# DLRM CIN tower: one concatenated table gathered with fields on partitions, embeddings turned on the tensor engine, pair products as a 2×2 grid of loaded factors

A Trainium2 kernel in raw Bass, reviewed for correctness before it was run.

## The reference

~~~python
import numpy as np
import jax
import jax.numpy as jnp
def _softmax(x, axis=-1):
    return jax.nn.softmax(x, axis=axis)
def _gelu(x):
    return jax.nn.gelu(x, approximate=True)
def _silu(x):
    return jax.nn.silu(x)
def _sigmoid(x):
    return jax.nn.sigmoid(x)
def _layernorm(x, axis=-1, eps=1e-05):
    m = jnp.mean(x, axis=axis, keepdims=True)
    v = jnp.var(x, axis=axis, keepdims=True)
    return (x - m) / jnp.sqrt(v + eps)
def _scatter_add(tgt, idx, src, axis=0):
    return tgt.at[idx].add(src)
def _segment_sum(src, seg, n):
    return jax.ops.segment_sum(src, seg, n)
kernel_name = 'mk_dlrm_tower_d1_rec_r8_a10dfa'
def setup_inputs(seed: int=0):
    np.random.seed(seed)
    _w = jnp.asarray
    def _rec_inputs():
        import jax
        import jax.numpy as jnp
        _tk = jax.random.key(seed)
        dense_ctx = jax.random.normal(jax.random.fold_in(_tk, 190), (1024, 16), jnp.float32)
        ids = jnp.stack([jax.random.randint(jax.random.fold_in(_tk, 200 + f), (1024,), 0, v, jnp.int32) for f, v in enumerate([12500, 125000, 125000, 12500, 1250, 125000, 1250, 1000, 1000, 12500, 1000, 1000, 12500, 1250, 1000, 1250, 1000, 125000, 1250, 1250, 125000, 1000, 125000, 1250, 1000, 12500, 1000, 1250, 1250, 1250, 1250, 125000])], axis=1)
        tbl_0 = 0.05 * jax.random.normal(jax.random.fold_in(_tk, 500 + 0), (12500, 32), jnp.float32)
        tbl_1 = 0.05 * jax.random.normal(jax.random.fold_in(_tk, 500 + 1), (125000, 32), jnp.float32)
        tbl_2 = 0.05 * jax.random.normal(jax.random.fold_in(_tk, 500 + 2), (125000, 32), jnp.float32)
        tbl_3 = 0.05 * jax.random.normal(jax.random.fold_in(_tk, 500 + 3), (12500, 32), jnp.float32)
        tbl_4 = 0.05 * jax.random.normal(jax.random.fold_in(_tk, 500 + 4), (1250, 32), jnp.float32)
        tbl_5 = 0.05 * jax.random.normal(jax.random.fold_in(_tk, 500 + 5), (125000, 32), jnp.float32)
        tbl_6 = 0.05 * jax.random.normal(jax.random.fold_in(_tk, 500 + 6), (1250, 32), jnp.float32)
        tbl_7 = 0.05 * jax.random.normal(jax.random.fold_in(_tk, 500 + 7), (1000, 32), jnp.float32)
        tbl_8 = 0.05 * jax.random.normal(jax.random.fold_in(_tk, 500 + 8), (1000, 32), jnp.float32)
        tbl_9 = 0.05 * jax.random.normal(jax.random.fold_in(_tk, 500 + 9), (12500, 32), jnp.float32)
        tbl_10 = 0.05 * jax.random.normal(jax.random.fold_in(_tk, 500 + 10), (1000, 32), jnp.float32)
        tbl_11 = 0.05 * jax.random.normal(jax.random.fold_in(_tk, 500 + 11), (1000, 32), jnp.float32)
        tbl_12 = 0.05 * jax.random.normal(jax.random.fold_in(_tk, 500 + 12), (12500, 32), jnp.float32)
        tbl_13 = 0.05 * jax.random.normal(jax.random.fold_in(_tk, 500 + 13), (1250, 32), jnp.float32)
        tbl_14 = 0.05 * jax.random.normal(jax.random.fold_in(_tk, 500 + 14), (1000, 32), jnp.float32)
        tbl_15 = 0.05 * jax.random.normal(jax.random.fold_in(_tk, 500 + 15), (1250, 32), jnp.float32)
        tbl_16 = 0.05 * jax.random.normal(jax.random.fold_in(_tk, 500 + 16), (1000, 32), jnp.float32)
        tbl_17 = 0.05 * jax.random.normal(jax.random.fold_in(_tk, 500 + 17), (125000, 32), jnp.float32)
        tbl_18 = 0.05 * jax.random.normal(jax.random.fold_in(_tk, 500 + 18), (1250, 32), jnp.float32)
        tbl_19 = 0.05 * jax.random.normal(jax.random.fold_in(_tk, 500 + 19), (1250, 32), jnp.float32)
        tbl_20 = 0.05 * jax.random.normal(jax.random.fold_in(_tk, 500 + 20), (125000, 32), jnp.float32)
        tbl_21 = 0.05 * jax.random.normal(jax.random.fold_in(_tk, 500 + 21), (1000, 32), jnp.float32)
        tbl_22 = 0.05 * jax.random.normal(jax.random.fold_in(_tk, 500 + 22), (125000, 32), jnp.float32)
        tbl_23 = 0.05 * jax.random.normal(jax.random.fold_in(_tk, 500 + 23), (1250, 32), jnp.float32)
        tbl_24 = 0.05 * jax.random.normal(jax.random.fold_in(_tk, 500 + 24), (1000, 32), jnp.float32)
        tbl_25 = 0.05 * jax.random.normal(jax.random.fold_in(_tk, 500 + 25), (12500, 32), jnp.float32)
        tbl_26 = 0.05 * jax.random.normal(jax.random.fold_in(_tk, 500 + 26), (1000, 32), jnp.float32)
        tbl_27 = 0.05 * jax.random.normal(jax.random.fold_in(_tk, 500 + 27), (1250, 32), jnp.float32)
        tbl_28 = 0.05 * jax.random.normal(jax.random.fold_in(_tk, 500 + 28), (1250, 32), jnp.float32)
        tbl_29 = 0.05 * jax.random.normal(jax.random.fold_in(_tk, 500 + 29), (1250, 32), jnp.float32)
        tbl_30 = 0.05 * jax.random.normal(jax.random.fold_in(_tk, 500 + 30), (1250, 32), jnp.float32)
        tbl_31 = 0.05 * jax.random.normal(jax.random.fold_in(_tk, 500 + 31), (125000, 32), jnp.float32)
        _rk = jax.random.fold_in(_tk, 7)
        W_top1 = 0.0606339 * jax.random.normal(jax.random.fold_in(_tk, 801), (272, 512), jnp.float32)
        W_top2 = 0.0441942 * jax.random.normal(jax.random.fold_in(_tk, 802), (512, 256), jnp.float32)
        W_top3 = 0.0625 * jax.random.normal(jax.random.fold_in(_tk, 803), (256, 1), jnp.float32)
        b_top1 = jnp.zeros((512,), jnp.float32)
        b_top2 = jnp.zeros((256,), jnp.float32)
        return (dense_ctx, ids, tbl_0, tbl_1, tbl_2, tbl_3, tbl_4, tbl_5, tbl_6, tbl_7, tbl_8, tbl_9, tbl_10, tbl_11, tbl_12, tbl_13, tbl_14, tbl_15, tbl_16, tbl_17, tbl_18, tbl_19, tbl_20, tbl_21, tbl_22, tbl_23, tbl_24, tbl_25, tbl_26, tbl_27, tbl_28, tbl_29, tbl_30, tbl_31, W_top1, b_top1, W_top2, b_top2, W_top3)
    dense_ctx, ids, tbl_0, tbl_1, tbl_2, tbl_3, tbl_4, tbl_5, tbl_6, tbl_7, tbl_8, tbl_9, tbl_10, tbl_11, tbl_12, tbl_13, tbl_14, tbl_15, tbl_16, tbl_17, tbl_18, tbl_19, tbl_20, tbl_21, tbl_22, tbl_23, tbl_24, tbl_25, tbl_26, tbl_27, tbl_28, tbl_29, tbl_30, tbl_31, W_top1, b_top1, W_top2, b_top2, W_top3 = _rec_inputs()
    def _L0_rec_setup():
        import jax, jax.numpy as jnp
        import numpy as np
        B, N, K = (256, 32, 32)
        CIN_SIZE = [128, 128]
        key = jax.random.key(seed)
        k1, k2, k3 = jax.random.split(key, 3)
        inputs = jax.random.normal(k1, (B, N, K), dtype=jnp.float32)
        W0 = jax.random.normal(k2, (N * N, CIN_SIZE[0]), dtype=jnp.float32) * 0.04
        W1 = jax.random.normal(k3, (N * CIN_SIZE[0], CIN_SIZE[1]), dtype=jnp.float32) * 0.02
        return {'inputs': inputs, 'W0': W0, 'W1': W1}
    _L0_rec_all = _L0_rec_setup()
    _L0_rec_in = {k: v for k, v in _L0_rec_all.items() if k in ('W0', 'W1')}
    del _L0_rec_all
    return {'dense_ctx': dense_ctx, 'ids': ids, 'tbl_0': tbl_0, 'tbl_1': tbl_1, 'tbl_2': tbl_2, 'tbl_3': tbl_3, 'tbl_4': tbl_4, 'tbl_5': tbl_5, 'tbl_6': tbl_6, 'tbl_7': tbl_7, 'tbl_8': tbl_8, 'tbl_9': tbl_9, 'tbl_10': tbl_10, 'tbl_11': tbl_11, 'tbl_12': tbl_12, 'tbl_13': tbl_13, 'tbl_14': tbl_14, 'tbl_15': tbl_15, 'tbl_16': tbl_16, 'tbl_17': tbl_17, 'tbl_18': tbl_18, 'tbl_19': tbl_19, 'tbl_20': tbl_20, 'tbl_21': tbl_21, 'tbl_22': tbl_22, 'tbl_23': tbl_23, 'tbl_24': tbl_24, 'tbl_25': tbl_25, 'tbl_26': tbl_26, 'tbl_27': tbl_27, 'tbl_28': tbl_28, 'tbl_29': tbl_29, 'tbl_30': tbl_30, 'tbl_31': tbl_31, 'W_top1': W_top1, 'b_top1': b_top1, 'W_top2': W_top2, 'b_top2': b_top2, 'W_top3': W_top3, 'L0_rec_W0': _L0_rec_in['W0'], 'L0_rec_W1': _L0_rec_in['W1']}
def reference(dense_ctx, ids, tbl_0, tbl_1, tbl_2, tbl_3, tbl_4, tbl_5, tbl_6, tbl_7, tbl_8, tbl_9, tbl_10, tbl_11, tbl_12, tbl_13, tbl_14, tbl_15, tbl_16, tbl_17, tbl_18, tbl_19, tbl_20, tbl_21, tbl_22, tbl_23, tbl_24, tbl_25, tbl_26, tbl_27, tbl_28, tbl_29, tbl_30, tbl_31, W_top1, b_top1, W_top2, b_top2, W_top3, L0_rec_W0, L0_rec_W1):
    import jax
    import jax.numpy as jnp
    def _L0_rec_ref(inputs, W0, W1):
        import jax, jax.numpy as jnp
        import numpy as np
        B, N, K = (256, 32, 32)
        CIN_SIZE = [128, 128]
        b, n, k = inputs.shape
        x = inputs
        res = []
        for W in (W0, W1):
            prev = x.shape[1]
            z = jnp.einsum('bhd,bmd->bhmd', inputs, x).reshape(b, n * prev, k)
            x = jnp.einsum('bpd,pj->bjd', z, W)
            res.append(x)
        out = jnp.sum(jnp.concatenate(res, axis=1), axis=-1)
        return out
    e = jnp.stack([tbl_0[ids[:, 0]], tbl_1[ids[:, 1]], tbl_2[ids[:, 2]], tbl_3[ids[:, 3]], tbl_4[ids[:, 4]], tbl_5[ids[:, 5]], tbl_6[ids[:, 6]], tbl_7[ids[:, 7]], tbl_8[ids[:, 8]], tbl_9[ids[:, 9]], tbl_10[ids[:, 10]], tbl_11[ids[:, 11]], tbl_12[ids[:, 12]], tbl_13[ids[:, 13]], tbl_14[ids[:, 14]], tbl_15[ids[:, 15]], tbl_16[ids[:, 16]], tbl_17[ids[:, 17]], tbl_18[ids[:, 18]], tbl_19[ids[:, 19]], tbl_20[ids[:, 20]], tbl_21[ids[:, 21]], tbl_22[ids[:, 22]], tbl_23[ids[:, 23]], tbl_24[ids[:, 24]], tbl_25[ids[:, 25]], tbl_26[ids[:, 26]], tbl_27[ids[:, 27]], tbl_28[ids[:, 28]], tbl_29[ids[:, 29]], tbl_30[ids[:, 30]], tbl_31[ids[:, 31]]], axis=1)
    z = _L0_rec_ref(e, L0_rec_W0, L0_rec_W1)
    z = z.reshape(z.shape[0], -1)
    h = jnp.concatenate([z, dense_ctx], axis=1)
    h = jnp.maximum(h @ W_top1 + b_top1, 0.0)
    h = jnp.maximum(h @ W_top2 + b_top2, 0.0)
    y = h @ W_top3
    return y
_drawn_inputs = setup_inputs
def setup_inputs(seed=0):
    import zlib
    import numpy as np
    out = dict(_drawn_inputs(seed))
    spreads = {'b_top1': (0.0, 0.1), 'b_top2': (0.0, 0.1)}
    factors = {'tbl_0': 4.61,
     'tbl_1': 4.969,
     'tbl_2': 4.815,
     'tbl_3': 5.208,
     'tbl_4': 4.885,
     'tbl_5': 4.97,
     'tbl_6': 4.971,
     'tbl_7': 5.186,
     'tbl_8': 5.024,
     'tbl_9': 4.932,
     'tbl_10': 4.631,
     'tbl_11': 5.052,
     'tbl_12': 5.215,
     'tbl_13': 4.79,
     'tbl_14': 4.898,
     'tbl_15': 4.766,
     'tbl_16': 5.259,
     'tbl_17': 5.055,
     'tbl_18': 5.463,
     'tbl_19': 5.092,
     'tbl_20': 4.78,
     'tbl_21': 4.988,
     'tbl_22': 5.023,
     'tbl_23': 5.026,
     'tbl_24': 5.037,
     'tbl_25': 4.935,
     'tbl_26': 4.587,
     'tbl_27': 5.153,
     'tbl_28': 5.121,
     'tbl_29': 5.042,
     'tbl_30': 4.735,
     'tbl_31': 4.638,
     'L0_rec_W1': 8.0}
    for name, (base, spread) in spreads.items():
        noise = np.random.default_rng([zlib.crc32(name.encode()), seed]).standard_normal(out[name].shape)
        drawn = base * np.exp(spread * noise) if base else spread * noise
        out[name] = jnp.asarray(drawn.astype(out[name].dtype))
    for name, factor in factors.items():
        out[name] = (out[name] * factor).astype(out[name].dtype)
    return out
~~~

## The kernel before

This version passed the check below.

~~~python
import concourse.bass as bass
from concourse import mybir
from contextlib import ExitStack
F32 = mybir.dt.float32
F32R = mybir.dt.float32r
I32 = mybir.dt.int32
ALU = mybir.AluOpType
ACT = mybir.ActivationFunctionType
AX = mybir.AxisListType
P = 128
N_FIELDS = 32
DIM = 32
SHIFTS = 4
ROWS = N_FIELDS + 4 * SHIFTS - 1
NQ = 4
def dlrm_cin_tower(nc, dense_t, ids, tables, w_top1, vec_in, w_top2, w0_pairs, w0_rest, w1, scratch, out):
    F, D, J = N_FIELDS, DIM, P
    B = out.shape[0]
    ND, H1, H2 = dense_t.shape[0], w_top1.shape[1], w_top2.shape[1]
    TILES = B // P
    BANK = 512
    CHUNKS = P * D // BANK
    TOTAL = TILES * CHUNKS
    PAIRS = TOTAL // 2
    COLS = P * D
    BC = BANK // D
    GU = BC // NQ
    KT1 = 2
    N1, N2 = H1 // P, H2 // P
    WHOLE = 1
    SPLIT = SHIFTS - WHOLE
    RING = 4
    ZB = 3
    BATCHES = ((0, 16), (16, 28), (28, 32))
    DUPS = ROWS - F
    ctx = ExitStack()
    with ctx:
        def sb(name, shape, dt=F32):
            return ctx.enter_context(nc.sbuf_tensor(name, shape, dt))
        def ps(name, shape):
            return ctx.enter_context(nc.psum_tensor(name, shape, F32))
        def sem(name):
            return ctx.enter_context(nc.semaphore(name))
        ident = sb("ident", [P, P])
        idc = sb("idc", [P, TILES, F], I32)
        w0f = sb("w0f", [P, SHIFTS, J])
        w0h = sb("w0h", [P, SPLIT, J], F32R)
        w0l = sb("w0l", [P, SPLIT, J], F32R)
        w16m = sb("w16m", [3 * F, 2, J], F32R)
        w1s = sb("w1s", [P, F, J])
        wt1 = sb("wt1", [P, KT1, H1])
        wt1d = sb("wt1d", [ND, H1])
        wt2 = sb("wt2", [P, N1, H2])
        dT = sb("dT", [ND, B])
        vec = sb("vec", [P, N1 + 2 * N2])
        emb = [sb(f"emb{i}", [P, F, D]) for i in range(2)]
        et = sb("et", [P, P // NQ, F])
        eblk = sb("eblk", [P, P // NQ, NQ, F])
        e4 = [sb(f"e4{i}", [P, BANK]) for i in range(RING)]
        r4 = [sb(f"r4{i}", [P, SHIFTS, BANK]) for i in range(RING)]
        b16 = [sb(f"b16{i}", [F, 2, BANK]) for i in range(2)]
        z = [sb(f"z{i}", [P, SHIFTS, BANK]) for i in range(ZB)]
        zh = [sb(f"zh{i}", [P, SPLIT, BANK], F32R) for i in range(2)]
        zl = [sb(f"zl{i}", [P, SPLIT, BANK], F32R) for i in range(2)]
        z16 = sb("z16", [F, BANK])
        z16p = [sb(f"z16p{i}", [3 * F, BANK], F32R) for i in range(2)]
        x1 = [sb(f"x1{i}", [P, BC, D]) for i in range(3)]
        x1t = [sb(f"x1t{i}", [P, GU, P]) for i in range(2)]
        G = sb("G", [P, F, P])
        zf = sb("zf", [P, KT1, B])
        h1 = sb("h1", [P, N1, P])
        h2 = sb("h2", [P, N2, P])
        y = [sb(f"y{i}", [1, P]) for i in range(2)]
        XO = [ps(f"XO{i}", [P, BANK]) for i in range(2)]
        U0 = [ps(f"U0{i}", [P, BANK]) for i in range(2)]
        U1 = [ps(f"U1{i}", [P, BANK]) for i in range(2)]
        WA = ps("WA", [P, BANK])
        M = ps("M", [P, N1, P])
        const_s = sem("const_s")
        ids_loaded = sem("ids_loaded")
        w0_loaded = sem("w0_loaded")
        w1_loaded = sem("w1_loaded")
        tower_loaded = sem("tower_loaded")
        prep = sem("prep")
        eblk_zero = sem("eblk_zero")
        gathered = [[sem(f"gathered{i}{j}") for j in range(len(BATCHES))] for i in range(2)]
        stored = sem("stored")
        et_done = sem("et_done")
        eblk_made = [sem(f"eblk_made{i}") for i in range(2)]
        loaded = [sem(f"loaded{i}") for i in range(RING)]
        loaded16 = [sem(f"loaded16{i}") for i in range(2)]
        z_done = sem("z_done")
        z16_done = sem("z16_done")
        zh_done = sem("zh_done")
        zl_done = sem("zl_done")
        z16h_done = sem("z16h_done")
        z16l_done = sem("z16l_done")
        x1_made = sem("x1_made")
        x1_kept = sem("x1_kept")
        xt_made = sem("xt_made")
        xt_kept = sem("xt_kept")
        g_made = sem("g_made")
        g_kept = sem("g_kept")
        summed = sem("summed")
        x2_made = sem("x2_made")
        x2_kept = sem("x2_kept")
        l1_made = sem("l1_made")
        l1_kept = sem("l1_kept")
        l2_made = sem("l2_made")
        l2_kept = sem("l2_kept")
        y_made = sem("y_made")
        y_kept = sem("y_kept")
        y_stored = [sem(f"y_stored{i}") for i in range(2)]
        def wait(eng, s, value):
            if value > 0:
                eng.wait_ge(s, value)
        LOADS = 16 * (1 + SHIFTS)
        STORES = 16 * NQ * (len(BATCHES) + 1)
        X2_AT, L1_AT, L2_AT, Y_AT = 10, 11, 12, 13
        LAST = CHUNKS * (TILES - 1) + Y_AT + 1
        def tile_at(i, lag):
            k, n = divmod(i - lag, CHUNKS)
            return k if n == 0 and 0 <= k < TILES else None
        block = ctx.enter_context(nc.Block())
        @block.sync
        def _(eng):
            eng.dma_start(idc[:, :, :], ids).then_inc(ids_loaded, 16)
            eng.dma_start(z[0][:, :, 0:J], w0_pairs[0]).then_inc(w0_loaded, 16)
            eng.dma_start(z[1][:, :, 0:J], w0_pairs[1]).then_inc(w0_loaded, 16)
            eng.dma_start(z[0][0:F, 0:2, J:2 * J], w0_rest[0]).then_inc(w0_loaded, 16)
            eng.dma_start(z[1][0:F, 0:2, J:2 * J], w0_rest[1]).then_inc(w0_loaded, 16)
            eng.dma_start(w1s[:, :, :], w1.rearrange("(h m) j -> m h j", m=P)).then_inc(w1_loaded, 16)
            eng.dma_start(wt1[:, :, :], w_top1[0:KT1 * P, :].rearrange("(t p) n -> p t n", p=P)).then_inc(tower_loaded, 16)
            eng.dma_start(wt1d[:, :], w_top1[KT1 * P:KT1 * P + ND, :]).then_inc(tower_loaded, 16)
            eng.dma_start(wt2[:, :, :], w_top2.rearrange("(t p) n -> p t n", p=P)).then_inc(tower_loaded, 16)
            eng.dma_start(vec[:, :], vec_in).then_inc(tower_loaded, 16)
            eng.dma_start(dT[:, :], dense_t).then_inc(tower_loaded, 16)
            def store(k, j):
                par = k % 2
                f0, f1 = BATCHES[j]
                eng.wait_ge(gathered[par][j], 16 * (f1 - f0) * (k // 2 + 1))
                runs = [(f0, f1, f0)] + ([(0, DUPS, F)] if j == 0 else [])
                for a, b, row in runs:
                    for v in range(NQ):
                        dst = bass.AP(scratch.tensor, scratch.offset + (k * ROWS + row) * COLS + v * D,
                                      [[NQ * D, F], [COLS, b - a], [1, D]])
                        eng.dma_start(dst, emb[par][F * v:F * v + F, a:b, :]).then_inc(stored, 16)
            def load(k, n):
                i = CHUNKS * k + n
                at = scratch.offset + k * ROWS * COLS + BANK * n
                wait(eng, z_done, i - RING + 1)
                eng.dma_start(e4[i % RING][:, :], bass.AP(scratch.tensor, at, [[COLS, F], [0, 4], [1, BANK]]))\
                   .then_inc(loaded[i % RING], 16)
                for t in range(SHIFTS):
                    eng.dma_start(r4[i % RING][:, t, :],
                                  bass.AP(scratch.tensor, at + 4 * t * COLS, [[COLS, F], [COLS, 4], [1, BANK]]))\
                       .then_inc(loaded[i % RING], 16)
                if n % 2 == 0:
                    p = i // 2
                    wait(eng, z16_done, p - 1)
                    for half in range(2):
                        eng.dma_start(b16[p % 2][:, half, :],
                                      bass.AP(scratch.tensor, at + half * (F // 2) * COLS,
                                              [[COLS, F // 2], [BANK, 2], [1, BANK]])).then_inc(loaded16[p % 2], 16)
            def spread(k, half):
                eng.wait_ge(et_done, k + 1)
                wait(eng, g_made, CHUNKS * (k - 1) + 4 * half + 4)
                g = slice(16 * half, 16 * half + 16)
                for v in range(NQ):
                    rows = slice(F * v, F * v + F)
                    eng.dma_start(eblk[rows, g, v, :], et[rows, g, :]).then_inc(eblk_made[half], 16)
            def result(k):
                eng.wait_ge(y_kept, k + 1)
                eng.dma_start(out[P * k:P * k + P, :].rearrange("b o -> o b"), y[k % 2][:, :]).then_inc(y_stored[k % 2], 16)
            for j in range(len(BATCHES)):
                store(0, j)
            eng.wait_ge(eblk_zero, 1)
            for k in range(TILES):
                eng.wait_ge(stored, STORES * (k + 1))
                for n in range(CHUNKS):
                    load(k, n)
                    if n == 3:
                        spread(k, 0)
                        if k == 0:
                            spread(k, 1)
                    if n == 5 and k + 1 < TILES:
                        store(k + 1, 0)
                if k:
                    spread(k, 1)
                if k > 1:
                    result(k - 2)
                if k + 1 < TILES:
                    store(k + 1, 1)
                    store(k + 1, 2)
            result(TILES - 2)
            result(TILES - 1)
            for par in range(2):
                eng.wait_ge(y_stored[par], 16 * (TILES // 2))
        @block.gpsimd
        def _(eng):
            eng.memset(ident[:, :], 0.0).then_inc(const_s, 1)
            eng.wait_ge(const_s, 1)
            eng.affine_select(out=ident[:, :], in_=ident[:, :], compare_op=ALU.not_equal, fill=1.0,
                              base=0, pattern=[[-1, P]], channel_multiplier=1).then_inc(const_s, 1)
            eng.wait_ge(ids_loaded, 16)
            for k in range(TILES):
                par = k % 2
                if k > 1:
                    eng.wait_ge(stored, STORES * (k - 1))
                    eng.wait_ge(et_done, k - 1)
                for j, (f0, f1) in enumerate(BATCHES):
                    for f in range(f0, f1):
                        eng.indirect_dma_start(emb[par][:, f, :], None, tables[f],
                                               bass.IndirectOffsetOnAxis(idc[:, k, f:f + 1], 0))\
                           .then_inc(gathered[par][j], 16)
        @block.scalar
        def _(eng):
            def copy(dst, src):
                return eng.activation(dst, src, ACT.Copy)
            def z_high(i):
                eng.wait_ge(z_done, i + 1)
                wait(eng, x1_made, i - 1)
                copy(zh[i % 2][:, :, :], z[i % ZB][:, WHOLE:, :]).then_inc(zh_done, 1)
            def z16_high(p):
                eng.wait_ge(z16_done, p + 1)
                wait(eng, x1_made, 2 * p - 2)
                for q in range(2):
                    copy(z16p[p % 2][F * q:F * q + F, :], z16[:, :]).then_inc(z16h_done, 1)
            def x1_copy(i):
                eng.wait_ge(x1_made, i + 1)
                wait(eng, xt_made, i - 2)
                wait(eng, summed, i - 2)
                copy(x1[i % 3][:, :, :], XO[i % 2][:, :].rearrange("p (b d) -> p b d", d=D)).then_inc(x1_kept, 1)
            def xt_copy(i):
                eng.wait_ge(xt_made, i + 1)
                wait(eng, g_made, i - 1)
                copy(x1t[i % 2][:, :, :], U0[i % 2][:, :].rearrange("p (u m) -> p u m", m=P)).then_inc(xt_kept, 1)
            def g_copy(i):
                k, n = divmod(i, CHUNKS)
                eng.wait_ge(g_made, i + 1)
                if n == 0:
                    wait(eng, x2_made, k)
                copy(G[:, :, BC * n:BC * n + BC], U1[i % 2][:, :].rearrange("p (b h) -> p h b", h=F)).then_inc(g_kept, 1)
            def x2_copy(k):
                eng.wait_ge(x2_made, k + 1)
                copy(zf[:, 1, P * k:P * k + P], WA[:, 0:P]).then_inc(x2_kept, 1)
            def hidden1(k):
                eng.wait_ge(l1_made, k + 1)
                wait(eng, l2_made, k)
                for a in range(N1):
                    eng.activation(h1[:, a, :], M[:, a, :], ACT.Relu, bias=vec[:, a:a + 1]).then_inc(l1_kept, 1)
            def hidden2(k):
                eng.wait_ge(l2_made, k + 1)
                wait(eng, y_made, k)
                for a in range(N2):
                    eng.activation(h2[:, a, :], M[:, a, :], ACT.Relu, bias=vec[:, N1 + a:N1 + a + 1]).then_inc(l2_kept, 1)
            def y_copy(k):
                eng.wait_ge(y_made, k + 1)
                wait(eng, y_stored[k % 2], 16 * (k // 2))
                copy(y[k % 2][:, :], M[0:1, 0, :]).then_inc(y_kept, 1)
            eng.wait_ge(tower_loaded, 16 * 5)
            for i in range(-1, LAST + 1):
                if 0 <= i + 1 < TOTAL:
                    z_high(i + 1)
                    if (i + 1) % 2 == 0:
                        z16_high((i + 1) // 2)
                if 0 <= i - 1 < TOTAL:
                    x1_copy(i - 1)
                if 0 <= i - 2 < TOTAL:
                    xt_copy(i - 2)
                if 0 <= i - 3 < TOTAL:
                    g_copy(i - 3)
                if tile_at(i, X2_AT + 1) is not None:
                    x2_copy(tile_at(i, X2_AT + 1))
                if tile_at(i, L1_AT + 1) is not None:
                    hidden1(tile_at(i, L1_AT + 1))
                if tile_at(i, L2_AT + 1) is not None:
                    hidden2(tile_at(i, L2_AT + 1))
                if tile_at(i, Y_AT + 1) is not None:
                    y_copy(tile_at(i, Y_AT + 1))
        @block.vector
        def _(eng):
            eng.memset(eblk[:, :, :, :], 0.0).then_inc(eblk_zero, 1)
            eng.wait_ge(w0_loaded, 16 * 4)
            rest = z[0][0:F, 0:2, J:2 * J]
            eng.tensor_tensor(w0f[:, :, :], z[0][:, :, 0:J], z[1][:, :, 0:J], ALU.add).then_inc(prep, 1)
            eng.tensor_tensor(rest, rest, z[1][0:F, 0:2, J:2 * J], ALU.add).then_inc(prep, 1)
            eng.wait_ge(prep, 2)
            eng.tensor_copy(w0h[:, :, :], w0f[:, WHOLE:, :]).then_inc(prep, 1)
            eng.tensor_copy(w16m[0:F, :, :], rest).then_inc(prep, 1)
            eng.tensor_copy(w16m[2 * F:3 * F, :, :], rest).then_inc(prep, 1)
            eng.wait_ge(prep, 5)
            eng.tensor_tensor(w0l[:, :, :], w0f[:, WHOLE:, :], w0h[:, :, :].bitcast(F32), ALU.subtract).then_inc(prep, 1)
            eng.tensor_tensor(w16m[F:2 * F, :, :], rest, w16m[0:F, :, :].bitcast(F32), ALU.subtract).then_inc(prep, 1)
            eng.wait_ge(prep, 7)
            def turn(k):
                par = k % 2
                for j, (f0, f1) in enumerate(BATCHES):
                    eng.wait_ge(gathered[par][j], 16 * (f1 - f0) * (k // 2 + 1))
                if k:
                    for half in range(2):
                        eng.wait_ge(eblk_made[half], 16 * NQ * k)
                eng.transpose(et[:, :, :].rearrange("p g h -> p h g"), emb[par][:, :, :]).then_inc(et_done, 1)
            def products(i):
                s = i % RING
                eng.wait_ge(loaded[s], LOADS * (i // RING + 1))
                wait(eng, x1_made, i - ZB + 1)
                e4b = bass.AP(e4[s][:, :].tensor, e4[s][:, :].offset, [list(e4[s][:, :].ap[0]), [0, SHIFTS], [1, BANK]])
                eng.tensor_tensor(z[i % ZB][:, :, :], r4[s][:, :, :], e4b, ALU.mult).then_inc(z_done, 1)
            def products16(p):
                eng.wait_ge(loaded16[p % 2], 16 * 2 * (p // 2 + 1))
                wait(eng, z16h_done, 2 * p)
                wait(eng, z16l_done, p)
                eng.tensor_tensor(z16[:, :], b16[p % 2][:, 0, :], b16[p % 2][:, 1, :], ALU.mult).then_inc(z16_done, 1)
            def z_low(i):
                eng.wait_ge(zh_done, i + 1)
                wait(eng, x1_made, i - 1)
                eng.tensor_tensor(zl[i % 2][:, :, :], z[i % ZB][:, WHOLE:, :], zh[i % 2][:, :, :].bitcast(F32), ALU.subtract)\
                   .then_inc(zl_done, 1)
            def z16_low(p):
                eng.wait_ge(z16h_done, 2 * p + 2)
                zp = z16p[p % 2]
                eng.tensor_tensor(zp[2 * F:3 * F, :], z16[:, :], zp[0:F, :].bitcast(F32), ALU.subtract).then_inc(z16l_done, 1)
            def sum_d(i):
                eng.wait_ge(x1_kept, i + 1)
                eng.tensor_reduce(zf[:, 0, BC * i:BC * i + BC], x1[i % 3][:, :, :], AX.X, ALU.add).then_inc(summed, 1)
            turn(0)
            for i in range(-2, TOTAL + 2):
                if i + 2 < TOTAL:
                    products(i + 2)
                    if (i + 2) % 2 == 0:
                        products16((i + 2) // 2)
                if 0 <= i + 1 < TOTAL:
                    z_low(i + 1)
                    if (i + 1) % 2 == 0:
                        z16_low((i + 1) // 2)
                if i - 2 >= 0:
                    sum_d(i - 2)
                if i >= 0 and i % CHUNKS == 5 and i // CHUNKS + 1 < TILES:
                    turn(i // CHUNKS + 1)
        @block.tensor
        def _(eng):
            def products(i):
                zb, b, o = z[i % ZB], i % 2, XO[i % 2][:, :]
                wait(eng, x1_kept, i - 1)
                eng.wait_ge(z_done, i + 1)
                for t in range(WHOLE):
                    eng.matmul(o, w0f[:, t, :], zb[:, t, :], start=(t == 0), stop=False)
                eng.wait_ge(zh_done, i + 1)
                for t in range(SPLIT):
                    eng.matmul(o, w0h[:, t, :], zh[b][:, t, :], start=(WHOLE == 0 and t == 0), stop=False)
                    eng.matmul(o, w0l[:, t, :], zh[b][:, t, :], start=False, stop=False)
                eng.wait_ge(zl_done, i + 1)
                for t in range(SPLIT):
                    eng.matmul(o, w0h[:, t, :], zl[b][:, t, :], start=False, stop=False)
                eng.wait_ge(z16l_done, i // 2 + 1)
                eng.matmul(o, w16m[:, i % 2, :], z16p[i // 2 % 2][:, :], start=False, stop=True).then_inc(x1_made, 1)
            def transposes(i):
                eng.wait_ge(x1_kept, i + 1)
                wait(eng, xt_kept, i - 1)
                flat = x1[i % 3][:, :, :].rearrange("p b d -> p (b d)")
                for u in range(GU):
                    t = eng.transpose(U0[i % 2][:, P * u:P * u + P], flat[:, P * u:P * u + P], ident[:, :])
                t.then_inc(xt_made, 1)
            def g_products(i):
                k, n = divmod(i, CHUNKS)
                eng.wait_ge(xt_kept, i + 1)
                wait(eng, g_kept, i - 1)
                if n % 4 == 0:
                    eng.wait_ge(eblk_made[n // 4], 16 * NQ * (k + 1))
                for u in range(GU):
                    m = eng.matmul(U1[i % 2][:, P * u:P * u + P], x1t[i % 2][:, u, :],
                                   eblk[:, GU * n + u, :, :].rearrange("p v h -> p (v h)"), start=True, stop=True)
                m.then_inc(g_made, 1)
            def x2_products(k):
                eng.wait_ge(g_kept, CHUNKS * (k + 1))
                wait(eng, x2_kept, k)
                for h in range(F):
                    m = eng.matmul(WA[:, 0:P], w1s[:, h, :], G[:, h, :], start=(h == 0), stop=(h == F - 1))
                m.then_inc(x2_made, 1)
            def hidden1(k):
                rows = slice(P * k, P * k + P)
                eng.wait_ge(x2_kept, k + 1)
                eng.wait_ge(summed, CHUNKS * (k + 1))
                wait(eng, y_kept, k)
                for a in range(N1):
                    cols = slice(P * a, P * a + P)
                    for c in range(KT1):
                        eng.matmul(M[:, a, :], wt1[:, c, cols], zf[:, c, rows], start=(c == 0), stop=False)
                    m = eng.matmul(M[:, a, :], wt1d[:, cols], dT[:, rows], start=False, stop=True)
                m.then_inc(l1_made, 1)
            def hidden2(k):
                eng.wait_ge(l1_kept, N1 * (k + 1))
                for a in range(N2):
                    cols = slice(P * a, P * a + P)
                    for c in range(N1):
                        m = eng.matmul(M[:, a, :], wt2[:, c, cols], h1[:, c, :], start=(c == 0), stop=(c == N1 - 1))
                m.then_inc(l2_made, 1)
            def result(k):
                eng.wait_ge(l2_kept, N2 * (k + 1))
                for a in range(N2):
                    w = N1 + N2 + a
                    m = eng.matmul(M[0:1, 0, :], vec[:, w:w + 1], h2[:, a, :], start=(a == 0), stop=(a == N2 - 1))
                m.then_inc(y_made, 1)
            eng.wait_ge(const_s, 2)
            eng.wait_ge(prep, 7)
            eng.wait_ge(w1_loaded, 16)
            eng.wait_ge(tower_loaded, 16 * 5)
            for i in range(LAST):
                if i < TOTAL:
                    products(i)
                if 0 <= i - 1 < TOTAL:
                    transposes(i - 1)
                if 0 <= i - 2 < TOTAL:
                    g_products(i - 2)
                if tile_at(i, X2_AT) is not None:
                    x2_products(tile_at(i, X2_AT))
                if tile_at(i, L1_AT) is not None:
                    hidden1(tile_at(i, L1_AT))
                if tile_at(i, L2_AT) is not None:
                    hidden2(tile_at(i, L2_AT))
                if tile_at(i, Y_AT) is not None:
                    result(tile_at(i, Y_AT))
def kernel(**inputs):
    import numpy as np
    import concourse.bacc as bacc
    from concourse.bass_utils import run_bass_kernel_spmd
    F, D = N_FIELDS, DIM
    ids = np.asarray(inputs["ids"])
    batch = ids.shape[0]
    w0 = np.asarray(inputs["L0_rec_W0"])
    n_out = w0.shape[1]
    first = np.zeros((2, P, SHIFTS, n_out), w0.dtype)
    for h in range(F):
        for s in range(4):
            for t in range(SHIFTS):
                m = (h + 4 * t + s) % F
                first[0, 4 * h + s, t] = w0[F * h + m]
                if m != h:
                    first[1, 4 * h + s, t] = w0[F * m + h]
    rest = np.zeros((2, F, 2, n_out), w0.dtype)
    for h in range(F // 2):
        for x in range(2):
            rest[0, 2 * h + x, x] = w0[F * h + h + F // 2]
            rest[1, 2 * h + x, x] = w0[F * (h + F // 2) + h]
    tiles = ids.reshape(batch // P, P // NQ, NQ, F).transpose(2, 1, 0, 3).reshape(P, batch // P, F)
    vec = np.concatenate([np.asarray(inputs[n]).reshape(-1, P) for n in ("b_top1", "b_top2", "W_top3")]).T
    laid = {"dense_t": np.asarray(inputs["dense_ctx"]).T, "ids": tiles, "W_top1": inputs["W_top1"], "vec": vec,
            "W_top2": inputs["W_top2"], "W0_pairs": first, "W0_rest": rest, "W1": inputs["L0_rec_W1"]}
    laid.update({f"tbl_{f}": inputs[f"tbl_{f}"] for f in range(F)})
    nc = bacc.Bacc("TRN2", target_bir_lowering=False, num_devices=1)
    arrays, aps = {}, {}
    for name, value in laid.items():
        a = np.ascontiguousarray(value)
        arrays[f"in_{name}"] = a
        aps[name] = nc.dram_tensor(f"in_{name}", a.shape, mybir.dt.from_np(a.dtype), kind="ExternalInput").ap()
    scratch = nc.dram_tensor("scratch", (batch // P, ROWS, P * D), F32).ap()
    out = nc.dram_tensor("out_y", (batch, 1), F32, kind="ExternalOutput").ap()
    dlrm_cin_tower(nc, aps["dense_t"], aps["ids"], [aps[f"tbl_{f}"] for f in range(F)], aps["W_top1"], aps["vec"],
                   aps["W_top2"], aps["W0_pairs"], aps["W0_rest"], aps["W1"], scratch, out)
    r = run_bass_kernel_spmd(nc, [arrays], core_ids=[0])
    return r.results[0]["out_y"]
~~~

## The change

The change puts field and sample quarter on the partitions of the gathered embeddings, using one concatenated table and per-partition row bases, so that each half tile goes to DRAM scratch in two long-run DMAs. A chunk's four shifted products now come from two repeated and two shifted factor loads instead of one plus four. The block-diagonal embedding operand is built by PE transposes into `WA` and four ScalarE copies, replacing the VectorE transpose and the spread DMAs. The freed SBUF pays for a fifth load slot, and a second product group stays in full fp32.

~~~diff
--- before.py
+++ after.py
@@ -1,7 +1,8 @@
 import concourse.bass as bass
 from concourse import mybir
 from contextlib import ExitStack
+import itertools
 F32 = mybir.dt.float32
 F32R = mybir.dt.float32r
 I32 = mybir.dt.int32
 ALU = mybir.AluOpType
@@ -10,11 +11,15 @@
 P = 128
 N_FIELDS = 32
 DIM = 32
 SHIFTS = 4
-ROWS = N_FIELDS + 4 * SHIFTS - 1
 NQ = 4
-def dlrm_cin_tower(nc, dense_t, ids, tables, w_top1, vec_in, w_top2, w0_pairs, w0_rest, w1, scratch, out):
+DUPS = 16
+ROWS = N_FIELDS + DUPS
+def factors(h, s, t):
+    a, b = t // 2, t % 2
+    return (h + 4 - 4 * a) % N_FIELDS, (h + 4 + s + 8 * b) % N_FIELDS
+def dlrm_cin_tower(nc, dense_t, ids, bases, table, w_top1, vec_in, w_top2, w0_pairs, w0_rest, w1, scratch, out):
     F, D, J = N_FIELDS, DIM, P
     B = out.shape[0]
     ND, H1, H2 = dense_t.shape[0], w_top1.shape[1], w_top2.shape[1]
     TILES = B // P
@@ -26,14 +31,16 @@
     BC = BANK // D
     GU = BC // NQ
     KT1 = 2
     N1, N2 = H1 // P, H2 // P
-    WHOLE = 1
+    WHOLE = 2
     SPLIT = SHIFTS - WHOLE
-    RING = 4
+    RING = 5
     ZB = 3
-    BATCHES = ((0, 16), (16, 28), (28, 32))
-    DUPS = ROWS - F
+    RUN = COLS // NQ
+    HALVES = 2
+    HG = P // NQ // HALVES
+    EARLY = 3
     ctx = ExitStack()
     with ctx:
         def sb(name, shape, dt=F32):
             return ctx.enter_context(nc.sbuf_tensor(name, shape, dt))
@@ -41,9 +48,11 @@
             return ctx.enter_context(nc.psum_tensor(name, shape, F32))
         def sem(name):
             return ctx.enter_context(nc.semaphore(name))
         ident = sb("ident", [P, P])
-        idc = sb("idc", [P, TILES, F], I32)
+        idc = sb("idc", [P, TILES, P // NQ], I32)
+        base = sb("base", [P, 1], I32)
+        rows = sb("rows", [P, TILES, P // NQ], I32)
         w0f = sb("w0f", [P, SHIFTS, J])
         w0h = sb("w0h", [P, SPLIT, J], F32R)
         w0l = sb("w0l", [P, SPLIT, J], F32R)
         w16m = sb("w16m", [3 * F, 2, J], F32R)
@@ -52,13 +61,11 @@
         wt1d = sb("wt1d", [ND, H1])
         wt2 = sb("wt2", [P, N1, H2])
         dT = sb("dT", [ND, B])
         vec = sb("vec", [P, N1 + 2 * N2])
-        emb = [sb(f"emb{i}", [P, F, D]) for i in range(2)]
-        et = sb("et", [P, P // NQ, F])
+        emb = [sb(f"emb{i}", [P, P // NQ, D]) for i in range(2)]
         eblk = sb("eblk", [P, P // NQ, NQ, F])
-        e4 = [sb(f"e4{i}", [P, BANK]) for i in range(RING)]
-        r4 = [sb(f"r4{i}", [P, SHIFTS, BANK]) for i in range(RING)]
+        fac = [sb(f"fac{i}", [P, SHIFTS, BANK]) for i in range(RING)]
         b16 = [sb(f"b16{i}", [F, 2, BANK]) for i in range(2)]
         z = [sb(f"z{i}", [P, SHIFTS, BANK]) for i in range(ZB)]
         zh = [sb(f"zh{i}", [P, SPLIT, BANK], F32R) for i in range(2)]
         zl = [sb(f"zl{i}", [P, SPLIT, BANK], F32R) for i in range(2)]
@@ -82,12 +89,13 @@
         w1_loaded = sem("w1_loaded")
         tower_loaded = sem("tower_loaded")
         prep = sem("prep")
         eblk_zero = sem("eblk_zero")
-        gathered = [[sem(f"gathered{i}{j}") for j in range(len(BATCHES))] for i in range(2)]
-        stored = sem("stored")
-        et_done = sem("et_done")
-        eblk_made = [sem(f"eblk_made{i}") for i in range(2)]
+        rows_made = sem("rows_made")
+        gathered = [[sem(f"gathered{i}{j}") for j in range(HALVES)] for i in range(2)]
+        stored = [sem(f"stored{j}") for j in range(HALVES)]
+        et_made = sem("et_made")
+        eblk_made = sem("eblk_made")
         loaded = [sem(f"loaded{i}") for i in range(RING)]
         loaded16 = [sem(f"loaded16{i}") for i in range(2)]
         z_done = sem("z_done")
         z16_done = sem("z16_done")
@@ -113,19 +121,24 @@
         y_stored = [sem(f"y_stored{i}") for i in range(2)]
         def wait(eng, s, value):
             if value > 0:
                 eng.wait_ge(s, value)
-        LOADS = 16 * (1 + SHIFTS)
-        STORES = 16 * NQ * (len(BATCHES) + 1)
+        LOADS = 16 * SHIFTS
+        STORES = 16 * 2
         X2_AT, L1_AT, L2_AT, Y_AT = 10, 11, 12, 13
         LAST = CHUNKS * (TILES - 1) + Y_AT + 1
+        def place(n, start=0):
+            half, s = divmod(n, NQ)
+            at = start + P // NQ * s + BC * half
+            return slice(at, at + BC)
         def tile_at(i, lag):
             k, n = divmod(i - lag, CHUNKS)
             return k if n == 0 and 0 <= k < TILES else None
         block = ctx.enter_context(nc.Block())
         @block.sync
         def _(eng):
             eng.dma_start(idc[:, :, :], ids).then_inc(ids_loaded, 16)
+            eng.dma_start(base[:, :], bases).then_inc(ids_loaded, 16)
             eng.dma_start(z[0][:, :, 0:J], w0_pairs[0]).then_inc(w0_loaded, 16)
             eng.dma_start(z[1][:, :, 0:J], w0_pairs[1]).then_inc(w0_loaded, 16)
             eng.dma_start(z[0][0:F, 0:2, J:2 * J], w0_rest[0]).then_inc(w0_loaded, 16)
             eng.dma_start(z[1][0:F, 0:2, J:2 * J], w0_rest[1]).then_inc(w0_loaded, 16)
@@ -134,65 +147,51 @@
             eng.dma_start(wt1d[:, :], w_top1[KT1 * P:KT1 * P + ND, :]).then_inc(tower_loaded, 16)
             eng.dma_start(wt2[:, :, :], w_top2.rearrange("(t p) n -> p t n", p=P)).then_inc(tower_loaded, 16)
             eng.dma_start(vec[:, :], vec_in).then_inc(tower_loaded, 16)
             eng.dma_start(dT[:, :], dense_t).then_inc(tower_loaded, 16)
-            def store(k, j):
+            def store(k, half):
                 par = k % 2
-                f0, f1 = BATCHES[j]
-                eng.wait_ge(gathered[par][j], 16 * (f1 - f0) * (k // 2 + 1))
-                runs = [(f0, f1, f0)] + ([(0, DUPS, F)] if j == 0 else [])
-                for a, b, row in runs:
-                    for v in range(NQ):
-                        dst = bass.AP(scratch.tensor, scratch.offset + (k * ROWS + row) * COLS + v * D,
-                                      [[NQ * D, F], [COLS, b - a], [1, D]])
-                        eng.dma_start(dst, emb[par][F * v:F * v + F, a:b, :]).then_inc(stored, 16)
+                eng.wait_ge(gathered[par][half], 16 * HG * (k // 2 + 1))
+                for row, n in ((0, P), (F, NQ * DUPS)):
+                    dst = bass.AP(scratch.tensor, scratch.offset + (k * ROWS + row) * COLS + BANK * half,
+                                  [[RUN, n], [1, BANK]])
+                    eng.dma_start(dst, emb[par][0:n, HG * half:HG * half + HG, :].rearrange("p g d -> p (g d)"))\
+                       .then_inc(stored[half], 16)
             def load(k, n):
                 i = CHUNKS * k + n
-                at = scratch.offset + k * ROWS * COLS + BANK * n
+                half, s = divmod(n, NQ)
+                at = scratch.offset + k * ROWS * COLS + RUN * s + BANK * half
+                if s == 0:
+                    eng.wait_ge(stored[half], STORES * (k + 1))
                 wait(eng, z_done, i - RING + 1)
-                eng.dma_start(e4[i % RING][:, :], bass.AP(scratch.tensor, at, [[COLS, F], [0, 4], [1, BANK]]))\
-                   .then_inc(loaded[i % RING], 16)
-                for t in range(SHIFTS):
-                    eng.dma_start(r4[i % RING][:, t, :],
-                                  bass.AP(scratch.tensor, at + 4 * t * COLS, [[COLS, F], [COLS, 4], [1, BANK]]))\
+                for a in range(2):
+                    eng.dma_start(fac[i % RING][:, a, :],
+                                  bass.AP(scratch.tensor, at + (4 - 4 * a) * COLS, [[COLS, F], [0, 4], [1, BANK]]))\
+                       .then_inc(loaded[i % RING], 16)
+                for b in range(2):
+                    eng.dma_start(fac[i % RING][:, 2 + b, :],
+                                  bass.AP(scratch.tensor, at + (4 + 8 * b) * COLS, [[COLS, F], [COLS, 4], [1, BANK]]))\
                        .then_inc(loaded[i % RING], 16)
                 if n % 2 == 0:
                     p = i // 2
                     wait(eng, z16_done, p - 1)
-                    for half in range(2):
-                        eng.dma_start(b16[p % 2][:, half, :],
-                                      bass.AP(scratch.tensor, at + half * (F // 2) * COLS,
-                                              [[COLS, F // 2], [BANK, 2], [1, BANK]])).then_inc(loaded16[p % 2], 16)
-            def spread(k, half):
-                eng.wait_ge(et_done, k + 1)
-                wait(eng, g_made, CHUNKS * (k - 1) + 4 * half + 4)
-                g = slice(16 * half, 16 * half + 16)
-                for v in range(NQ):
-                    rows = slice(F * v, F * v + F)
-                    eng.dma_start(eblk[rows, g, v, :], et[rows, g, :]).then_inc(eblk_made[half], 16)
+                    for side in range(2):
+                        eng.dma_start(b16[p % 2][:, side, :],
+                                      bass.AP(scratch.tensor, at + side * (F // 2) * COLS,
+                                              [[COLS, F // 2], [RUN, 2], [1, BANK]])).then_inc(loaded16[p % 2], 16)
             def result(k):
                 eng.wait_ge(y_kept, k + 1)
                 eng.dma_start(out[P * k:P * k + P, :].rearrange("b o -> o b"), y[k % 2][:, :]).then_inc(y_stored[k % 2], 16)
-            for j in range(len(BATCHES)):
-                store(0, j)
-            eng.wait_ge(eblk_zero, 1)
-            for k in range(TILES):
-                eng.wait_ge(stored, STORES * (k + 1))
-                for n in range(CHUNKS):
-                    load(k, n)
-                    if n == 3:
-                        spread(k, 0)
-                        if k == 0:
-                            spread(k, 1)
-                    if n == 5 and k + 1 < TILES:
-                        store(k + 1, 0)
-                if k:
-                    spread(k, 1)
-                if k > 1:
-                    result(k - 2)
-                if k + 1 < TILES:
-                    store(k + 1, 1)
-                    store(k + 1, 2)
+            store(0, 0)
+            for i in range(TOTAL):
+                k, n = divmod(i, CHUNKS)
+                load(k, n)
+                if i + EARLY < TOTAL and (i + EARLY) % NQ == 0:
+                    j = (i + EARLY) // NQ
+                    store(j // HALVES, j % HALVES)
+                if n == 0 and k > 2:
+                    result(k - 3)
+            result(TILES - 3)
             result(TILES - 2)
             result(TILES - 1)
             for par in range(2):
                 eng.wait_ge(y_stored[par], 16 * (TILES // 2))
@@ -201,19 +200,19 @@
             eng.memset(ident[:, :], 0.0).then_inc(const_s, 1)
             eng.wait_ge(const_s, 1)
             eng.affine_select(out=ident[:, :], in_=ident[:, :], compare_op=ALU.not_equal, fill=1.0,
                               base=0, pattern=[[-1, P]], channel_multiplier=1).then_inc(const_s, 1)
-            eng.wait_ge(ids_loaded, 16)
+            eng.wait_ge(rows_made, 1)
             for k in range(TILES):
                 par = k % 2
-                if k > 1:
-                    eng.wait_ge(stored, STORES * (k - 1))
-                    eng.wait_ge(et_done, k - 1)
-                for j, (f0, f1) in enumerate(BATCHES):
-                    for f in range(f0, f1):
-                        eng.indirect_dma_start(emb[par][:, f, :], None, tables[f],
-                                               bass.IndirectOffsetOnAxis(idc[:, k, f:f + 1], 0))\
-                           .then_inc(gathered[par][j], 16)
+                for half in range(HALVES):
+                    if k > 1:
+                        eng.wait_ge(stored[half], STORES * (k - 1))
+                        eng.wait_ge(et_made, HALVES * (k - 2) + half + 1)
+                    for g in range(HG * half, HG * half + HG):
+                        eng.indirect_dma_start(emb[par][:, g, :], None, table,
+                                               bass.IndirectOffsetOnAxis(rows[:, k, g:g + 1], 0))\
+                           .then_inc(gathered[par][half], 16)
         @block.scalar
         def _(eng):
             def copy(dst, src):
                 return eng.activation(dst, src, ACT.Copy)
@@ -234,14 +233,21 @@
             def xt_copy(i):
                 eng.wait_ge(xt_made, i + 1)
                 wait(eng, g_made, i - 1)
                 copy(x1t[i % 2][:, :, :], U0[i % 2][:, :].rearrange("p (u m) -> p u m", m=P)).then_inc(xt_kept, 1)
+            def eblk_copy(k, half):
+                eng.wait_ge(et_made, HALVES * k + half + 1)
+                wait(eng, g_made, CHUNKS * (k - 1) + NQ * half + NQ)
+                for v in range(NQ):
+                    r = slice(F * v, F * v + F)
+                    copy(eblk[r, 16 * half:16 * half + 16, v, :].rearrange("p (g s) h -> p g s h", s=NQ),
+                         WA[r, :].rearrange("p (g h s) -> p g s h", g=NQ, s=NQ)).then_inc(eblk_made, 1)
             def g_copy(i):
                 k, n = divmod(i, CHUNKS)
                 eng.wait_ge(g_made, i + 1)
                 if n == 0:
                     wait(eng, x2_made, k)
-                copy(G[:, :, BC * n:BC * n + BC], U1[i % 2][:, :].rearrange("p (b h) -> p h b", h=F)).then_inc(g_kept, 1)
+                copy(G[:, :, place(n)], U1[i % 2][:, :].rearrange("p (b h) -> p h b", h=F)).then_inc(g_kept, 1)
             def x2_copy(k):
                 eng.wait_ge(x2_made, k + 1)
                 copy(zf[:, 1, P * k:P * k + P], WA[:, 0:P]).then_inc(x2_kept, 1)
             def hidden1(k):
@@ -258,15 +264,18 @@
                 eng.wait_ge(y_made, k + 1)
                 wait(eng, y_stored[k % 2], 16 * (k // 2))
                 copy(y[k % 2][:, :], M[0:1, 0, :]).then_inc(y_kept, 1)
             eng.wait_ge(tower_loaded, 16 * 5)
+            eng.wait_ge(eblk_zero, 1)
             for i in range(-1, LAST + 1):
                 if 0 <= i + 1 < TOTAL:
                     z_high(i + 1)
                     if (i + 1) % 2 == 0:
                         z16_high((i + 1) // 2)
                 if 0 <= i - 1 < TOTAL:
                     x1_copy(i - 1)
+                if 0 <= i < TOTAL and i % NQ == 0:
+                    eblk_copy(*divmod(i // NQ, HALVES))
                 if 0 <= i - 2 < TOTAL:
                     xt_copy(i - 2)
                 if 0 <= i - 3 < TOTAL:
                     g_copy(i - 3)
@@ -279,8 +288,12 @@
                 if tile_at(i, Y_AT + 1) is not None:
                     y_copy(tile_at(i, Y_AT + 1))
         @block.vector
         def _(eng):
+            eng.wait_ge(ids_loaded, 16 * 2)
+            ids_flat = idc[:, :, :].rearrange("p k g -> p (k g)")
+            every = bass.AP(base[:, :].tensor, base[:, :].offset, [list(base[:, :].ap[0]), [0, TILES * P // NQ]])
+            eng.tensor_tensor(rows[:, :, :].rearrange("p k g -> p (k g)"), ids_flat, every, ALU.add).then_inc(rows_made, 1)
             eng.memset(eblk[:, :, :, :], 0.0).then_inc(eblk_zero, 1)
             eng.wait_ge(w0_loaded, 16 * 4)
             rest = z[0][0:F, 0:2, J:2 * J]
             eng.tensor_tensor(w0f[:, :, :], z[0][:, :, 0:J], z[1][:, :, 0:J], ALU.add).then_inc(prep, 1)
@@ -292,22 +305,17 @@
             eng.wait_ge(prep, 5)
             eng.tensor_tensor(w0l[:, :, :], w0f[:, WHOLE:, :], w0h[:, :, :].bitcast(F32), ALU.subtract).then_inc(prep, 1)
             eng.tensor_tensor(w16m[F:2 * F, :, :], rest, w16m[0:F, :, :].bitcast(F32), ALU.subtract).then_inc(prep, 1)
             eng.wait_ge(prep, 7)
-            def turn(k):
-                par = k % 2
-                for j, (f0, f1) in enumerate(BATCHES):
-                    eng.wait_ge(gathered[par][j], 16 * (f1 - f0) * (k // 2 + 1))
-                if k:
-                    for half in range(2):
-                        eng.wait_ge(eblk_made[half], 16 * NQ * k)
-                eng.transpose(et[:, :, :].rearrange("p g h -> p h g"), emb[par][:, :, :]).then_inc(et_done, 1)
             def products(i):
                 s = i % RING
                 eng.wait_ge(loaded[s], LOADS * (i // RING + 1))
                 wait(eng, x1_made, i - ZB + 1)
-                e4b = bass.AP(e4[s][:, :].tensor, e4[s][:, :].offset, [list(e4[s][:, :].ap[0]), [0, SHIFTS], [1, BANK]])
-                eng.tensor_tensor(z[i % ZB][:, :, :], r4[s][:, :, :], e4b, ALU.mult).then_inc(z_done, 1)
+                f = fac[s][:, :, :]
+                equal = bass.AP(f.tensor, f.offset, [list(f.ap[0]), [BANK, 2], [0, 2], [1, BANK]])
+                turned = bass.AP(f.tensor, f.offset + 2 * BANK, [list(f.ap[0]), [0, 2], [BANK, 2], [1, BANK]])
+                eng.tensor_tensor(z[i % ZB][:, :, :].rearrange("p (a b) n -> p a b n", b=2), equal, turned, ALU.mult)\
+                   .then_inc(z_done, 1)
             def products16(p):
                 eng.wait_ge(loaded16[p % 2], 16 * 2 * (p // 2 + 1))
                 wait(eng, z16h_done, 2 * p)
                 wait(eng, z16l_done, p)
@@ -322,10 +330,10 @@
                 zp = z16p[p % 2]
                 eng.tensor_tensor(zp[2 * F:3 * F, :], z16[:, :], zp[0:F, :].bitcast(F32), ALU.subtract).then_inc(z16l_done, 1)
             def sum_d(i):
                 eng.wait_ge(x1_kept, i + 1)
-                eng.tensor_reduce(zf[:, 0, BC * i:BC * i + BC], x1[i % 3][:, :, :], AX.X, ALU.add).then_inc(summed, 1)
-            turn(0)
+                k, n = divmod(i, CHUNKS)
+                eng.tensor_reduce(zf[:, 0, place(n, P * k)], x1[i % 3][:, :, :], AX.X, ALU.add).then_inc(summed, 1)
             for i in range(-2, TOTAL + 2):
                 if i + 2 < TOTAL:
                     products(i + 2)
                     if (i + 2) % 2 == 0:
@@ -335,10 +343,8 @@
                     if (i + 1) % 2 == 0:
                         z16_low((i + 1) // 2)
                 if i - 2 >= 0:
                     sum_d(i - 2)
-                if i >= 0 and i % CHUNKS == 5 and i // CHUNKS + 1 < TILES:
-                    turn(i // CHUNKS + 1)
         @block.tensor
         def _(eng):
             def products(i):
                 zb, b, o = z[i % ZB], i % 2, XO[i % 2][:, :]
@@ -361,21 +367,31 @@
                 flat = x1[i % 3][:, :, :].rearrange("p b d -> p (b d)")
                 for u in range(GU):
                     t = eng.transpose(U0[i % 2][:, P * u:P * u + P], flat[:, P * u:P * u + P], ident[:, :])
                 t.then_inc(xt_made, 1)
+            def emb_transposes(k, half):
+                eng.wait_ge(gathered[k % 2][half], 16 * HG * (k // 2 + 1))
+                wait(eng, eblk_made, NQ * (HALVES * k + half))
+                wait(eng, x2_kept, k if half else k - 1)
+                for q in range(NQ):
+                    g = HG * half + NQ * q
+                    t = eng.transpose(WA[:, P * q:P * q + P], emb[k % 2][:, g:g + NQ, :].rearrange("p g d -> p (g d)"), ident[:, :])
+                t.then_inc(et_made, 1)
             def g_products(i):
                 k, n = divmod(i, CHUNKS)
+                half, s = divmod(n, NQ)
                 eng.wait_ge(xt_kept, i + 1)
                 wait(eng, g_kept, i - 1)
-                if n % 4 == 0:
-                    eng.wait_ge(eblk_made[n // 4], 16 * NQ * (k + 1))
+                if s == 0:
+                    eng.wait_ge(eblk_made, NQ * (HALVES * k + half + 1))
                 for u in range(GU):
                     m = eng.matmul(U1[i % 2][:, P * u:P * u + P], x1t[i % 2][:, u, :],
-                                   eblk[:, GU * n + u, :, :].rearrange("p v h -> p (v h)"), start=True, stop=True)
+                                   eblk[:, 16 * half + NQ * u + s, :, :].rearrange("p v h -> p (v h)"), start=True, stop=True)
                 m.then_inc(g_made, 1)
             def x2_products(k):
                 eng.wait_ge(g_kept, CHUNKS * (k + 1))
                 wait(eng, x2_kept, k)
+                wait(eng, eblk_made, min(NQ * (HALVES * (k + 1) + 1), NQ * HALVES * TILES))
                 for h in range(F):
                     m = eng.matmul(WA[:, 0:P], w1s[:, h, :], G[:, h, :], start=(h == 0), stop=(h == F - 1))
                 m.then_inc(x2_made, 1)
             def hidden1(k):
@@ -408,8 +424,10 @@
             eng.wait_ge(tower_loaded, 16 * 5)
             for i in range(LAST):
                 if i < TOTAL:
                     products(i)
+                if i < TOTAL and i % NQ == 0:
+                    emb_transposes(*divmod(i // NQ, HALVES))
                 if 0 <= i - 1 < TOTAL:
                     transposes(i - 1)
                 if 0 <= i - 2 < TOTAL:
                     g_products(i - 2)
@@ -433,30 +451,33 @@
     first = np.zeros((2, P, SHIFTS, n_out), w0.dtype)
     for h in range(F):
         for s in range(4):
             for t in range(SHIFTS):
-                m = (h + 4 * t + s) % F
-                first[0, 4 * h + s, t] = w0[F * h + m]
-                if m != h:
-                    first[1, 4 * h + s, t] = w0[F * m + h]
+                a, b = factors(h, s, t)
+                first[0, 4 * h + s, t] = w0[F * a + b]
+                if a != b:
+                    first[1, 4 * h + s, t] = w0[F * b + a]
     rest = np.zeros((2, F, 2, n_out), w0.dtype)
     for h in range(F // 2):
         for x in range(2):
             rest[0, 2 * h + x, x] = w0[F * h + h + F // 2]
             rest[1, 2 * h + x, x] = w0[F * (h + F // 2) + h]
-    tiles = ids.reshape(batch // P, P // NQ, NQ, F).transpose(2, 1, 0, 3).reshape(P, batch // P, F)
+    tiles = ids.reshape(batch // P, NQ, P // NQ, F).transpose(3, 1, 0, 2).reshape(P, batch // P, P // NQ)
+    tables = [np.asarray(inputs[f"tbl_{f}"]) for f in range(F)]
+    starts = [0] + list(itertools.accumulate(len(t) for t in tables))[:F - 1]
+    bases = np.repeat(np.array(starts, ids.dtype), NQ).reshape(P, 1)
     vec = np.concatenate([np.asarray(inputs[n]).reshape(-1, P) for n in ("b_top1", "b_top2", "W_top3")]).T
     laid = {"dense_t": np.asarray(inputs["dense_ctx"]).T, "ids": tiles, "W_top1": inputs["W_top1"], "vec": vec,
-            "W_top2": inputs["W_top2"], "W0_pairs": first, "W0_rest": rest, "W1": inputs["L0_rec_W1"]}
-    laid.update({f"tbl_{f}": inputs[f"tbl_{f}"] for f in range(F)})
+            "W_top2": inputs["W_top2"], "W0_pairs": first, "W0_rest": rest, "W1": inputs["L0_rec_W1"],
+            "bases": bases, "table": np.concatenate(tables)}
     nc = bacc.Bacc("TRN2", target_bir_lowering=False, num_devices=1)
     arrays, aps = {}, {}
     for name, value in laid.items():
         a = np.ascontiguousarray(value)
         arrays[f"in_{name}"] = a
         aps[name] = nc.dram_tensor(f"in_{name}", a.shape, mybir.dt.from_np(a.dtype), kind="ExternalInput").ap()
     scratch = nc.dram_tensor("scratch", (batch // P, ROWS, P * D), F32).ap()
     out = nc.dram_tensor("out_y", (batch, 1), F32, kind="ExternalOutput").ap()
-    dlrm_cin_tower(nc, aps["dense_t"], aps["ids"], [aps[f"tbl_{f}"] for f in range(F)], aps["W_top1"], aps["vec"],
+    dlrm_cin_tower(nc, aps["dense_t"], aps["ids"], aps["bases"], aps["table"], aps["W_top1"], aps["vec"],
                    aps["W_top2"], aps["W0_pairs"], aps["W0_rest"], aps["W1"], scratch, out)
     r = run_bass_kernel_spmd(nc, [arrays], core_ids=[0])
     return r.results[0]["out_y"]
~~~

## The check

The check is the build for the chip, then a run in the instruction-level simulator with its race detector on. The run must end, and the outputs must be finite and agree with the reference within bounds. The ways it can end:

A. it passes
B. a data race: two accesses to the same memory (SBUF, PSUM or DRAM) that nothing orders, a PSUM bank conflict among them
C. a semaphore race: a wait that different increments can meet, or an increment or clear that is not ordered with a wait and can change what the wait sees
D. deadlock or hang: instructions wait on each other for ever, whether the build finds the cycle, the simulator stops, or the run times out
E. NaN or inf turns up in an output or on the way
F. wrong values: finite, but they differ from the reference by more than the check allows
G. a read of memory that was never written or still holds another tile's data, or an access out of bounds
H. the build refuses the kernel: no space, an operand or instruction that the hardware rules do not allow, or a check of the builder such as low-precision accumulation
I. the chip stops the program with an error

## The review, before the run

**`WA`, the place that deserves the least trust.** One PSUM bank now serves two producers.
- On the tensor engine `emb_transposes(k, half)` runs at trip 8k+4·half and `x2_products(k)` at 8k+10. The order is therefore E(k+1,0), X2(k), E(k+1,1), E(k+2,0), X2(k+1).
- E(k+1,1) must follow the evacuation of X2(k). `wait(eng, x2_kept, k if half else k - 1)` asks for k+1 there. E(k+2,0) also asks for k+1, which is right because X2(k+1) has not run yet.
- X2(k) must follow the copies of E(k+1,0). Its wait is 4·(2(k+1)+1), capped at 64 for the last tile, and 64 is the total of 16 copies times 4.
- E itself waits for `eblk_made` 4·(2k+half), which is every earlier copy. Write after read and bank sharing are ordered.

**Deadlock.**
- ScalarE trip i stops in `eblk_copy` for tensor trip i. That trip needs `products(i)` (x1_copy(i-2) and z_high(i), both in scalar trip i-1) and `x2_kept` from scalar trip 8k+3. All are earlier.
- `hidden2(k)` at tensor trip 8k+12 follows E(k+1,1), so scalar `hidden1` behind the copy is reachable.
- Sync blocks in `store` at i=4j-3, after load 4j-3. The gathers of half j wait only for half j-4.
- `result(k-3)` at i=8k needs scalar trip 8k-10. Results 0–4 are issued in the loop and 5–7 after it.

**Semaphore counts.**
- `gathered`: 16 gathers × 16 = 256 per half, matching `16 * HG * (k // 2 + 1)`. Tile k+2 cannot issue until `stored` and `et_made` prove that both waiters passed.
- `stored[half]`: 2×16 = 32. `store(k+1, half)` comes after the load that waited for tile k, so two tiles never share the count in flight.
- `loaded`: 4×16 = 64. Slot reuse waits for `z_done` ≥ i-4, which is `products(i-5)`.
- `ids_loaded`: two DMAs, waited at 32.

**`eblk`.**
- ScalarE waits for `eblk_zero` before its first copy. Later copies wait for `g_made` 8(k-1)+4·half+4, the last reader of that half. Off-diagonal blocks keep their zeros.
- `WA[32v+d, 128q+4h+s]` holds sample 32s+16·half+4q+v. The copy puts it in slot 16·half+4q+s, and `g_products` reads `16 * half + NQ * u + s`. These agree.

**Scratch and products.**
- Partition 4f+s lands at `RUN`·(4f+s), so a column is 32·sample+d.
- Factor rows are h+4-4a (at most 35) and h+4+s+8b (at most 46). Rows 0–47 are all written, because `DUPS` is 16.
- The pair difference is s+4a+8b, which covers 0–15 once for every base. Difference 16 stays in `b16`, whose chunk step is now `RUN`; even n keeps both chunks in one half.
- `factors` packs the weights with the same t=2a+b, and the diagonal is not doubled.

**Sample order.** `place(n)` gives 32s+16·half for both `G` and `zf`, which is natural order and matches `dense_t` and `out`.

**Indices.** The concatenated table has fewer than one million rows. The Trainium skill's VectorE page says integer operands are exact below 2^24, so the int32 base addition is exact. `rows_made` orders it before the gathers.

**`emb` reuse.** A gather into a half waits for that half's stores and PE reads. The halves are disjoint columns.

**Build limits.**
- SBUF totals about 198,200 bytes per partition, below the previous version's roughly 210,500. PSUM is still 8 banks.
- The new VectorE and ScalarE operands have three free dimensions. The skill's page on DVE operands and state gives `tensor_tensor` three 3-D patterns, which fits. The partial copies start on quadrant boundaries.

**Numerics.** fp32 product groups rise from one to two and the split groups fall to two, so precision does not worsen. Four fp32 transposes into one bank repeat the pattern already used for `U0`.

Remaining doubt lies in the three-dimensional operands and in a missed edge on `WA`.

A 87%, B 3%, C 1%, D 2%, E 1%, F 2%, G 1%, H 2%, I 1%.

Forecast: A

## The result

The version passed the check. It also gave the right result on a Trainium2 chip.

## Why

The build, the simulator with its race detector, and a chip run all came out right. The orderings below are read from the code. No run with a part left out is shown, so every slip named here is marked not run.

**`WA`, shared by `emb_transposes` and `x2_products`.**
- `emb_transposes(k, half)` runs at tensor trip 8k+4·half, and `x2_products(k)` at trip 8k+10.
- `wait(eng, x2_kept, k if half else k - 1)` makes the half-1 transposes of tile k+1 (trip 8k+12) follow the copy of product k.
- `hidden1(k)` gives the same order. It waits for `x2_kept` ≥ k+1 at trip 8k+11 on the same queue.
- Before `x2_products(k)`, the wait on `eblk_made` asks for 4·(2(k+1)+1). For k < 7, `g_products(8k+8)`, earlier in the same trip, asks for the same value. For k = 7 the capped value is 64, which `g_products(60)` asks for at trip 62. These two edges on this bank are therefore each held at least twice, and dropping only one of the two waits should leave the order on this bank intact (not run).
- The exact values still matter. If half 0 also asked for k, `emb_transposes(1, 0)` at trip 8 would wait for `x2_kept` 1. That count comes from ScalarE's `x2_copy(0)`, which waits for `x2_products(0)` at tensor trip 10, later in the waiting queue. That would hang (not run).
- Without the `min`, k = 7 would wait for 68. The 16 half tiles give only 16·4 = 64 increments, so that would hang too (not run).

**`eblk`.** `eblk_copy` waits for `g_made` at `CHUNKS * (k - 1) + NQ * half + NQ`, the last read of that half by the tile before. `eng.wait_ge(eblk_zero, 1)` puts the clearing before the first copy. The copies touch only the diagonal blocks, so the zeros elsewhere survive.

**`emb` and the scratch.** A gather for k > 1 waits for `STORES * (k - 1)` and for `HALVES * (k - 2) + half + 1`, so both the stores and the PE reads of tile k-2 are finished. For the loads, `store(k+1, half)` is issued at i = 8k+5+4·half. The load that waited for tile k's store of that half stood at i = 8k+4·half. Increments of two tiles on one `stored[half]` therefore never mix in that wait.

**Sample order.**
- Partition 4f+s holds samples 32s to 32s+31 of field f, so chunk n = 4·half+s covers samples 32s+16·half onward.
- `place(n)` writes both `G` and `zf` there, and `g_products` reads slot `16 * half + NQ * u + s`.
- The old index `GU * n + u` would give slot 4 instead of 1 at n = 1, u = 0. Products would then pair `x1` with other samples' embeddings, giving finite but wrong values (not run).

**Pair coverage.** The two factor rows differ by s+4a+8b, which takes each value from 0 to 15 once. Difference 16 stays in `b16`. The highest row read is 31+4+3+8 = 46, and `DUPS = 16` fills rows up to 47. `factors` packs the weights by the same t = 2a+b, and `if a != b` keeps the diagonal single.

**Numbers.** The concatenated table has 960,250 rows, so the int32 addition stays inside the range where the fp32 ALU is exact. Raising `WHOLE` to 2 keeps one more product group in full fp32.

The evidence does not settle which of the doubled waits could go. It also does not show how far the result lies inside the bounds, or whether the change is faster.

## On a chip

The Trainium skill's PSUM page says that two engines on one bank and quadrant at once raise an error, that colliding readers mostly get wrong data, and that near the edge of the overlap this happens even without the error. The waits read above keep TensorE and ScalarE apart on `WA`. Here a Trainium2 run also gave the right result, but the number of chip runs is not shown.

## The review in hindsight

The forecast was right. The deciding step was the trip order on `WA`, "E(k+1,0), X2(k), E(k+1,1), E(k+2,0), X2(k+1)", with the wait values that the review names there checked against it, the cap at 64 included.

That step could have narrowed the doubt further. The review still listed "a missed edge on `WA`" as remaining doubt. `hidden1(k)` at tensor trip 8k+11 already waits for `x2_kept` k+1, and `g_products(8k+8)`, or `g_products(60)` for the last tile, already waits for the `eblk_made` value that `x2_products(k)` needs. Both stand earlier in the same queue, so each edge has a second guard in the code.

One step claimed more than it supported. "The new VectorE and ScalarE operands have three free dimensions" was closed with a statement about `tensor_tensor` alone. The ScalarE copy from `WA` into `eblk`, which also has three free dimensions, had no support of its own. The build accepted it and the chip run came out right, so nothing followed from the gap.

## What to carry to other kernels

When a change lets two producers share one PSUM bank, write down their order in the queue trip by trip, then check each wait value against it at the first and last trips. A value that looks ahead to the next tile needs a cap on the last one, and a value one too high can ask for work that stands later in the same queue. When a layout change alters which samples a chunk holds, follow one sample index through every writer and reader of it.
